# A change to a kernel

A Trainium2 kernel in raw Bass. Each change is traced through the code before it is run; then its result is given, and at the end why.

## The inputs

From the reference program:

~~~python
kernel_name = 'mk_gnn_preln_d4_gnn_r64_111ab1'
~~~

The reference program's inputs, by name, type and shape:

~~~text
x: float32 [100000, 64]
src: int32 [50000]
dst: int32 [50000]
edge_type_16: int32 [50000]
L0_gnn_weight: float32 [16, 64, 64]
L1_gnn_Wl: float32 [3, 64, 64]
L1_gnn_Wr: float32 [3, 64, 64]
L1_gnn_b: float32 [3, 64]
L2_gnn_weight1: float32 [64, 64]
L2_gnn_weight2: float32 [64, 64]
L3_gnn_Wl1: float32 [128, 64]
L3_gnn_bl1: float32 [128]
L3_gnn_Wr1: float32 [128, 64]
L3_gnn_br1: float32 [128]
L3_gnn_att1: float32 [4, 32]
L3_gnn_bias1: float32 [128]
L3_gnn_Wl2: float32 [64, 128]
L3_gnn_bl2: float32 [64]
L3_gnn_Wr2: float32 [64, 128]
L3_gnn_br2: float32 [64]
L3_gnn_att2: float32 [1, 64]
L3_gnn_bias2: float32 [64]
~~~

## The kernel

This version passes the check below. Parts that the changes do not touch are left out, as marked.

~~~python
from contextlib import ExitStack
import numpy as np
import concourse.bass as bass
from concourse import mybir
ALU = mybir.AluOpType
ACT = mybir.ActivationFunctionType
F32 = mybir.dt.float32
F16 = mybir.dt.float16
I32 = mybir.dt.int32
AX_X = mybir.AxisListType.X
P = 128
N = 100000
E = 50000
D = 64
D2 = 2 * D
C = 28
CHUNKS = 14
TURNS = CHUNKS // 2
TILES = C * CHUNKS
# ... lines 20 to 22 left out
PC = 14
PCHUNKS = TILES // PC
# ... lines 25 to 32 left out
HEADS = 4
HI = (N >> 8) + 1
# ... lines 35 to 40 left out
HSLOT = 3 * (HI + 1) + 2 * 256
HCOLS = 4
HTURNS = TILES // (2 * HCOLS)
# ... lines 44 to 46 left out
class Chain:
    def __init__(self, eng, sem):
        self.eng, self.sem, self.n = eng, sem, 0
    def reset(self):
        if self.n:
            self.eng.wait_ge(self.sem, 1)
        self.eng.sem_clear(self.sem)
        self.n = 0
# ... lines 55 to 58 left out
def build_program(nc, x, src, dst, etype, w0, wl, wr, wb, w1, w2, gwl1, gbl1, gwr1, gbr1, gatt1, gbias1,
                  gwl2, gbl2, gwr2, gbr2, gatt2, gbias2, out):
    with ExitStack() as ctx:
        def sb(name, shape, dt=F32):
            return ctx.enter_context(nc.sbuf_tensor(name, shape, dt))
# ... lines 64 to 69 left out
        xsrc, xdst = rows("x_of_src"), rows("x_of_dst")
# ... lines 71 to 82 left out
        node_info = dram("node_info", [P * LOB * HI, 2])
# ... lines 84 to 93 left out
        EE = sb("EE", [P, 3 * HEADS, TILES])
        Ea, Eb, Ec = EE[:, 0:HEADS, :], EE[:, HEADS:2 * HEADS, :], EE[:, 2 * HEADS:, :]
        G = sb("G", [P, 2, C * D])
        XB = sb("XB", [P, 2, C * D])
        HH = sb("HH", [P, 2, C * D2])
        R = sb("R", [P, 2, C * D2])
        O = sb("O", [P, 2, C * D2])
        PG = sb("PG", [P, 2, PC * D])
        AT = sb("AT", [P, 2, 512])
        SX = sb("SX", [P, 2, 1024])
        XC = sb("XC", [P, C * D])
        SQ = sb("SQ", [P, C * D])
        IW = sb("IW", [P, 2, C], I32)
        st = sb("st", [P, 4, C])
        fw = sb("fw", [P, 2, 6, HCOLS])
        info = XC[:, 0:LOB * HI * 2].rearrange("p (l h c) -> p l h c", l=LOB, c=2)
        ident = sb("ident", [P, P])
        iota_h = sb("iota_h", [P, HI + 1], F16)
        relc = sb("relc", [P, RELS // 2])
# ... lines 113 to 118 stand in the diff
        W12 = sb("W12", [P, D])
        WG1 = sb("WG1", [P, 2 * D2])
        WG2 = sb("WG2", [P, D2])
        BS = sb("BS", [1, 3, D])
        BG2 = sb("BG2", [1, D2])
        ATTD = sb("ATTD", [P, HEADS])
        bl1b = sb("bl1b", [P, D2])
        blc = sb("blc", [P, 2])
        bsc = sb("bsc", [P, 4])
        attb2 = sb("attb2", [P, D])
        bias1c = sb("bias1c", [P, 1])
        bias2b = sb("bias2b", [P, D])
        CARRY = sb("CARRY", [P, P])
# ... lines 132 to 137 left out
        def sem(name):
            return ctx.enter_context(nc.semaphore(name))
# ... lines 140 to 152 left out
        s_move, s_place = sem("sort_dma_done"), [sem("records_placed0"), sem("records_placed1")]
        BITS = PAD.bit_length()
        SETUP_ASKS, PASS_ASKS = 3, 2
        g_flat, x_flat = (t.rearrange("p b n -> p (b n)") for t in (G[:], XB[:]))
        record = g_flat[:, 0:4 * TILES].bitcast(I32)
        fields_of = record.rearrange("p (t k) -> p k t", k=4)
        one, zeros, place, as_int = (g_flat[:, (4 + k) * TILES:(5 + k) * TILES] for k in range(4))
        number = x_flat[:, 0:TILES]
        all_sums, before_me, masked = (x_flat[:, TILES + k * P:TILES + (k + 1) * P] for k in range(3))
        few = x_flat[:, TILES + 3 * P:TILES + 3 * P + 8]
        w_record = x_flat[:, TILES + 4 * P:TILES + 4 * P + 4 * C].bitcast(I32)
        w_place = x_flat[:, TILES + 5 * P:TILES + 5 * P + C].bitcast(I32)
# ... lines 165 to 172 stand in the diff
        s_res = [sem("residual_loaded0"), sem("residual_loaded1")]
        s_turned, s_copied = sem("groups_transposed"), sem("transposed_copied")
        s_mult, s_out = sem("groups_multiplied"), sem("products_copied")
        s_ready, s_done = sem("chunk_ready"), sem("chunk_done")
        s_carry = sem("carry_multiplied")
        s_g = [[sem(f"gathered{b}_group{g}") for g in range(GROUPS)] for b in range(2)]
        s_scan = sem("chunk_scanned")
        s_patch, s_patched = sem("patch_rows_gathered"), sem("patch_rows_scattered")
        s_prep, s_lone = sem("prep_step"), sem("lone_xl2_stored")
        s_exp, s_elu = sem("exponentials_made"), sem("elu_made")
        s_sums, s_leaky, s_scored = sem("score_sums_copied"), sem("leaky_made"), sem("groups_scored")
        s_sm = sem("softmax_step")
# ... lines 185 to 205 left out
        def edge_units(v):
            made = [("step0", v), ("back2", v - 3)], [("step1", v - 1), ("sum", v - 1), ("back1", v - 2)], [("step2", v - 2), ("back0", v - 1)]
# ... lines 208 to 220 left out
        ident16, types16 = zeroh[:, 512 - P:], tmp[:].bitcast(F16)[:, 0:TILES]
        INFO = EE[:, 0:2, :].rearrange("p k t -> p (k t)").rearrange("p (t c) -> p t c", c=2)
# ... lines 223 to 229 left out
        flat = [t.rearrange("p b n -> p (b n)") for t in (R[:], O[:], PG[:], fw[:].rearrange("p b f k -> p b (f k)"))]
# ... lines 231 to 239 left out
        NLN = [[flat[1][0:NP_, 5 * NW + (5 * b + k) * NC:5 * NW + (5 * b + k + 1) * NC] for k in range(5)] for b in range(2)]
        def node_units(v):
            made = [("turn", v), ("step0", v - 1), ("step1", v - 2), ("step2", v - 3), ("back", v - 4)]
            return [(stage, w) for stage, w in made if 0 <= w < NGROUPS]
        RSTATS = flat[2][:, 0:6 * C].rearrange("p (c k) -> p c k", k=6)
        RLN = [flat[2][:, (6 + k) * C:(7 + k) * C] for k in range(6)]
        RNORMS = len(NORMS)
        by_feature = lambda t: t.rearrange("p (f t) -> p f t", t=C)
        REST = [by_feature(SQ[:]), by_feature(flat[1][:, 5 * NW + 10 * NC:5 * NW + 10 * NC + CD])]
        NEAR = [G[:, 0, :], G[:, 1, :], HH[:, 0, CD:], HH[:, 1, CD:]]
        NROUNDS = NGROUPS + 4
        NODE_UNITS = [unit for v in range(NROUNDS) for unit in node_units(v)]
# ... lines 252 to 257 stand in the diff
        HOT_T = [XB[:].bitcast(F16)[:, b, 0:HOT_COLS * TILES].rearrange("p (j n) -> p j n", n=TILES) for b in range(2)]
        HOT_AT = [flat[3][:, b * 2 * HOT_COLS:(b + 1) * 2 * HOT_COLS].rearrange("p (f j) -> p f j", f=2) for b in range(2)]
        SRC_P, SRC_T = EE[:, 8, :], EE[:, 9, :]
        MASKED = [SX[:].rearrange("p b n -> p (b n)"), EE[:, 6:, :].rearrange("p k t -> p (k t)")[:, 0:2048]]
        counts, before = {}, {}
        def plan(phase, **adds):
            for name, n in adds.items():
                before[phase, name] = counts.get(name, 0)
                counts[name] = counts.get(name, 0) + n
        plan("prep", patch=16, carry=1, ln=1)
        LAYERS = [f"layer{k}" for k in range(4)]
        for k, layer in enumerate(LAYERS):
            normed = k >= 2
# ... lines 271 to 292 left out
        def chunk(t, c, width):
            return t[:, bass.ds(c * width, width)]
# ... lines 295 to 298 left out
        def paired(eng, turns, body, start=0):
            with eng.Fori(start, turns) as it:
# ... lines 301 to 313 left out
        def _(sp):
# ... lines 315 to 330 left out
                      (bl1b[:], gbl1.partition_broadcast(P)), (blc[:, 0:1], gbl1.unsqueeze(1)), (blc[:, 1:2], gbr1.unsqueeze(1))]
            loads += [(ATTD[h * (D2 // HEADS):(h + 1) * (D2 // HEADS), h:h + 1], gatt1[h].unsqueeze(1)) for h in range(HEADS)]
            loads += [(bsc[r * D:(r + 1) * D, k:k + 1], wb[k].unsqueeze(1)) for r in range(2) for k in range(3)]
            loads += [(bsc[r * D:(r + 1) * D, 3:4], gbias2.unsqueeze(1)) for r in range(2)]
            assert len(loads) == WEIGHT_LOADS
            for to, of in loads:
                sp.dma_start(to, of).then_inc(s_w, 16)
            sp.wait_ge(s_order, 1)
            sp.dma_start(dst_line[1:ROWS + 1, :].rearrange("(p t) o -> p (t o)", t=TILES), dsti[:]).then_inc(s_line, 16)
            sp.dma_start(dst_line[0:1, :], colsi[0:1, NEG:NEG + 1]).then_inc(s_line, 16)
            sp.dma_start(dst_line[ROWS + 1:ROWS + 2, :], colsi[0:1, NEG:NEG + 1]).then_inc(s_line, 16)
            sp.wait_ge(s_line, 48)
            for to, at in ((Ea[:, 0, :], 0), (Ea[:, 1, :], 2)):
# ... lines 344 to 349 stand in the diff
            sp.wait_ge(s_info, 16)
            barrier()
# ... lines 352 to 362 stand in the diff
            for i in range(3):
                load_x(i)
            sp.wait_ge(s_h, 2)
            keep("lone0", lone[0], 0, G[:, 0, :])
            for i in range(CHUNKS + 2):
                now, chained, summed = i + 1, i - 1, i - 2
                if 0 <= summed < CHUNKS:
                    sp.wait_ge(s_lnorm3, 2 * summed + 2)
                    keep("lone3", lone[3], summed, O[:, summed % 2, 0:CD])
                if 0 <= chained < CHUNKS:
                    sp.wait_ge(s_put, UNIT_AT["back0", GROUPS * chained + GROUPS - 1] + 1)
                    keep("lone1", lone[1], chained, HH[:, chained % 2, 0:CD])
                    sp.wait_ge(s_put, UNIT_AT["back1", GROUPS * chained + GROUPS - 1] + 1)
                    keep("lone2", lone[2], chained, HH[:, chained % 2, CD:])
                if 0 <= summed < CHUNKS:
                    sp.wait_ge(s_norm0, 2 * summed + 2)
                    keep("table0", table[0], summed, R[:, summed % 2, CD:])
# ... lines 380 to 389 left out
                if 0 <= chained < CHUNKS:
                    sp.wait_ge(s_added, chained + 1)
                    sp.dma_start(chunk(resid[0], chained, CD), XD).then_inc(s_kept_res, 16)
# ... lines 393 to 402 left out
            def layer_streams(phase, late, stores, finished, c_of=lambda i: i):
# ... lines 404 to 413 left out
                def turn(i, it, b):
                    store(i, it, b)
                    load_late(i + 2, it + 1, b)
                paired(sp, TURNS - 1, turn)
# ... lines 418 to 429 left out
            def layer_program(k, layer):
                normed = k >= 2
                kept = 1 + normed
                def right_in(i, b):
                    sp.dma_start(cut(HH[:, b, :], D2)[:, :, D:], cut(chunk(table[k], i, CD))).then_inc(s_ld[b], 16)
                def residual_in(i, b):
                    sp.dma_start(XB[:, b, :], chunk(resid[k - 2], i, CD)).then_inc(s_res[b], 16)
                def states_out(i, b):
                    sp.dma_start(chunk(table[k + 1], i, CD), O[:, b, 0:CD]).then_inc(s_st[b], 16)
                    if normed:
                        sp.dma_start(chunk(resid[k - 1], i, CD), XB[:, b, :]).then_inc(s_st[b], 16)
                def stored(b, turns):
                    sp.wait_ge(s_st[b], before[layer, "st"] + 16 * kept * turns)
                def body(i, b, last_it, first=False, more=True):
                    sp.wait_ge(s_scan, before[layer, "scan"] + 1 + i)
                    sp.dma_start(chunk(total[k + 1], i, CD), R[:, b, 0:CD]).then_inc(s_tot[b], 16)
# ... lines 446 to 462 left out
                with sp.Fori(0, TURNS - 2) as it:
# ... lines 464 to 479 left out
            def att1_states(i, b):
                sp.dma_start(XB[:, b, :], chunk(table[4], i * (-1) + (CHUNKS - 1), CD)).then_inc(s_ld[b], 16)
            def att1_turn(i, it, b, more=True):
# ... lines 483 to 486 left out
                sp.dma_start(chunk(xl1, i * (-1) + (CHUNKS - 1), 2 * CD), O[:, b, :]).then_inc(s_st[b], 16)
# ... lines 488 to 495 left out
            def load_sums(i, b):
                sp.dma_start(XL[b], chunk(xl1, i, 2 * CD)).then_inc(s_ld[b], 16)
            def sums(i, it, b, more=True):
# ... lines 499 to 502 left out
                sp.dma_start(chunk(total_g1, i, 2 * CD), HH[:, b, :]).then_inc(s_st[b], 16)
                products_out("sum1")(i, b)
                sp.dma_start(chunk(table_l2, i, CD), O[:, b, 0:CD]).then_inc(s_rows[b], 16)
                sp.dma_start(chunk(table_r2, i, CD), O[:, b, CD:]).then_inc(s_rows[b], 16)
# ... lines 507 to 517 left out
            def load_nodes(k):
                sp.dma_start(XN[k % 7], chunk(x_nodes, k, NW)).then_inc(s_xn[k % 7], 16)
            def node_slot(j):
                if 0 <= j - NLAG < NCHUNKS:
                    sp.wait_ge(s_nadd, j - NLAG + 1)
                    sp.dma_start(chunk(out_nodes, j - NLAG, NW), RN[(j - NLAG) % 3]).then_inc(s_nout[(j - NLAG) % 3], 16)
                    if j - NLAG + 7 < NCHUNKS:
                        load_nodes(j - NLAG + 7)
            def dst_rows(i, b):
                sp.dma_start(XB[:, b, :], chunk(table_r2, CHUNKS - 1 - i, CD)).then_inc(s_ld[b], 16)
# ... lines 528 to 531 left out
            for i in range(CHUNKS):
# ... lines 533 to 535 left out
                sp.dma_start(chunk(xl2, CHUNKS - 1 - i, CD), NEAR[i % 4]).then_inc(s_kept_near[i % 4], 16)
# ... lines 537 to 547 left out
            layer_streams(
                "sum2", lambda c, b: [(G[:, b, :], chunk(xl2, c, CD)), (XB[:, b, :], chunk(resid[2], c, CD))],
                lambda c, b: [(chunk(total_g2, c, CD), R[:, b, 0:CD])], scattered)
# ... lines 551 to 554 left out
        def _(pool):
# ... lines 556 to 568 left out
            pool.iota(XC[:, 0:HI + 1].bitcast(I32), pattern=[[1, HI + 1]], base=0, channel_multiplier=0).then_inc(s_const, 1)
            pool.iota(Ea[:, 2, :].bitcast(I32), pattern=[[1, TILES]], base=0, channel_multiplier=TILES).then_inc(s_const, 1)
            pool.memset(PG[:], 0.0).then_inc(s_const, 1)
            def gather(to, table_, idx, bound, signal):
                return pool.indirect_dma_start(to, None, table_, bass.IndirectOffsetOnAxis(ap=idx, axis=0),
# ... lines 574 to 590 left out
            step.reset()
            with pool.If(disorder > 0):
# ... lines 593 to 597 left out
                with pool.Fori(0, BITS) as bit:
                    step.reset()
# ... lines 600 to 613 left out
                    with pool.Fori(0, TURNS) as it:
                        for b in range(2):
                            step.reset()
                            w = 2 * it + b
                            step(pool.tensor_copy(w_record, record[:, bass.ds(w * (4 * C), 4 * C)]))
                            step(pool.tensor_copy(w_place, places[:, bass.ds(w * C, C)]))
                            for j in range(C):
                                pool.indirect_dma_start(sort_rows, bass.IndirectOffsetOnAxis(ap=w_place[:, j:j + 1], axis=0),
                                                        w_record[:, 4 * j:4 * j + 4], None, bounds_check=ROWS - 1,
                                                        oob_is_err=False).then_inc(s_place[b], 16)
                            pool.wait_ge(s_place[b], bit * (TURNS * 16 * C) + it * (16 * C) + 16 * C)
                            settle()
                    pool.dma_start(record, sort_rows.rearrange("(p t) k -> p (t k)", t=TILES)).then_inc(s_move, 16)
                    moved_in_pass(3)
                    pool.drain().then_inc(s_moved, 1)
                step.reset()
            pool.wait_ge(s_order, 1)
            def keep_rows(turn):
                b, to = turn % 2, (xsrc, xdst)[turn // PCHUNKS]
                pool.wait_ge(s_pg[b], 16 * PC * (turn // 2 + 1))
                pool.dma_start(chunk(to, turn % PCHUNKS, PC * D), PG[:, b, :]).then_inc(s_pst[b], 16)
# ... lines 635 to 649 stand in the diff
            pool.wait_ge(s_infog, 16 * TILES)
            gather(PG[:, 0, 0:2], node_info, colsi[:, IX_LASTQ:IX_LASTQ + 1], P * LOB * HI - 1, s_patch)
            pool.iota(EE[:, 3, :].bitcast(I32), pattern=[[1, TILES]], base=0, channel_multiplier=TILES)
            pool.drain().then_inc(s_infoc, 1)
            def after(phase):
                pool.wait_ge(bar, 4 * BAR[phase])
            def gathers(phase, table_, idx, free):
                for i in range(CHUNKS):
                    b = i % 2
                    if i >= 2:
                        free(i, i // 2, b)
                    at = (i if phase in LAYERS else CHUNKS - 1 - i) * C
                    for j in range(C):
                        gather(G[:, b, j * D:(j + 1) * D], table_, idx[:, at + j:at + j + 1], table_.shape[0] - 1, s_g[b][j // G4])
            def scatter(of, table_, idx, bound, signal):
                return pool.indirect_dma_start(table_, bass.IndirectOffsetOnAxis(ap=idx, axis=0), of, None,
# ... lines 666 to 674 left out
            for k, layer in enumerate(LAYERS):
# ... lines 676 to 679 left out
                gather(R[:, 0, 0:D], by_row(total[k + 1]), at_tail, ROWS - 1, s_patch)
# ... lines 681 to 715 left out
            gather(R[:, 0, 0:D], by_row(total_g2), at_tail, ROWS - 1, s_patch)
            gather(XB[:, 0, 0:D], by_row(resid[2]), at_tail, ROWS - 1, s_patch)
            pool.wait_ge(s_sm, SM_STEPS)
            scatter(O[:, 0, 0:D], out, colsi[:, IX_OUT:IX_OUT + 1], N - 1, s_patched)
            pool.wait_ge(s_patched, counts["patched"])
        @block.vector
        def _(dve):
            step = Chain(dve, chv)
            barrier = Barrier(dve)
            cast, tt, ts = dve.tensor_copy, dve.tensor_tensor, dve.tensor_scalar
            def col(k):
                return cols[:, k:k + 1]
            def coli(k):
                return colsi[:, k:k + 1]
# ... lines 730 to 735 stand in the diff
            step(cast(iota_h[:], XC[:, 0:HI + 1].bitcast(I32)))
            step(cast(relc[:], XC[:, 0:RELS // 2].bitcast(I32)))
            step(ts(relc[0:D], relc[0:D], 2.0, None, ALU.mult))
            step(ts(relc[D:P], relc[D:P], 2.0, 1.0, ALU.mult, ALU.add))
            dve.wait_ge(s_in, 16 * 6)
            asked = 0
            def ask(ins):
                nonlocal asked
                asked += 1
                ins.then_inc(s_asked, 1)
            step(cast(number, dsti[:]))
            step(dve.memset(few[:], -1.0))
# ... lines 748 to 757 left out
            step.reset()
            with dve.If(disorder > 0):
# ... lines 760 to 764 left out
                with dve.Fori(0, BITS) as bit:
                    step.reset()
# ... lines 767 to 789 left out
                step.reset()
                for k, to in enumerate((dsti[:], srci[:], tmp[:].bitcast(I32))):
                    step(cast(to, fields_of[:, k + 1, :]))
                step.reset()
# ... lines 794 to 798 left out
            for k, (key, q) in enumerate(((srci, srcq), (dsti, dstq))):
                hi_f, lo_f = EE[:, 3 + 2 * k, :], EE[:, 4 + 2 * k, :]
# ... lines 801 to 807 left out
                step(dve.scalar_tensor_tensor(out=acc_f, in0=scr_f, scalar=float(LOB * HI), in1=hi_f, op0=ALU.mult, op1=ALU.add))
                step(ts(scr_i, key[:], 7, 1, ALU.logical_shift_right, ALU.bitwise_and))
                step(cast(scr_f, scr_i))
                step(dve.scalar_tensor_tensor(out=acc_f, in0=scr_f, scalar=float(HI), in1=acc_f, op0=ALU.mult, op1=ALU.add))
                step(cast(q[:], acc_f))
            step(ts(col(SCR), acc_f[:, TILES - 1:TILES], float(P * LOB * HI - 1), None, ALU.min))
# ... lines 814 to 820 left out
            step(tt(same[:], dst_f, prev_f, ALU.is_equal))
            step(tt(tail[:], dst_f, next_f, ALU.not_equal))
            step(tt(rest[:], dst_f, next_f, ALU.is_equal))
# ... lines 824 to 828 left out
            step(tt(col(WH), col(DF), col(DL), ALU.is_equal))
            step(ts(first_seg[:], dst_f, col(DF), None, ALU.is_equal))
            step(ts(last_seg[:], dst_f, col(DL), None, ALU.is_equal))
# ... lines 832 to 857 left out
            step(cast(EE[:, 7, :], prev_f.bitcast(I32)))
            step(ts(prev_f.bitcast(I32), scr_i, 255, None, ALU.bitwise_and))
            step(cast(EE[:, 8, :], prev_f.bitcast(I32)))
            dve.nop().then_inc(s_cols, 1)
            dve.wait_ge(s_trans, 1)
            step(ts(prod[:, 0:P], PS[:, 0, 0:P], col(DL), None, ALU.is_equal))
# ... lines 864 to 876 left out
            step(dve.memset(prod, 1.0))
            step(dve.tensor_tensor_scan(out=inv_in[:], data0=same[:], data1=prod, initial=0.0, op0=ALU.mult, op1=ALU.add))
            dve.nop().then_inc(s_keys, 1)
            dve.wait_ge(s_trans, 8)
            step(cast(col(CNT_C), PS[:, 3, 0:1]))
            step(dve.scalar_tensor_tensor(out=inv_in[:], in0=first_seg[:], scalar=col(CNT_C), in1=inv_in[:], op0=ALU.mult, op1=ALU.add))
            dve.nop().then_inc(s_keys, 1)
            dve.wait_ge(s_trans, 9)
            step(dve.reciprocal(rs_in[:], rs_in[:]))
            step(dve.reciprocal(inv_in[:], inv_in[:]))
            at_first_tail(col(INV_FT), inv_in[:])
            at_first_tail(col(RSIN_FT), rs_in[:])
            barrier()
            Rh = R[:, :, :].bitcast(F16)
            def hot(b):
                return Rh[:, b, 0:HCOLS * HSLOT].rearrange("p (k s) -> p k s", k=HCOLS)
            with dve.Fori(0, HTURNS) as it:
# ... lines 894 to 909 stand in the diff
            for l in range(LOB):
                step(cast(info[:, l, :, 1], PS[:, l, 0:HI]))
                step(cast(info[:, l, :, 0], PS[:, LOB + l, 0:HI]))
                step(dve.scalar_tensor_tensor(out=info[:, l, :, 0], in0=info[:, l, :, 0], scalar=256.0,
                                              in1=PS[:, 2 * LOB + l, 0:HI], op0=ALU.mult, op1=ALU.add))
            step(dve.memset(INFO, 0.0))
            dve.nop().then_inc(s_bins, 1)
            barrier()
            def norm(x_in, h_out, n, ln, parts=P):
                xc, sq = cut(XC[0:parts, 0:n * D]), cut(SQ[0:parts, 0:n * D])
                mean, var, dev, inv = (st[0:parts, k, 0:n] for k in range(4))
                step(dve.tensor_reduce(mean, cut(x_in), AX_X, ALU.add))
                step(ts(mean, mean, 1.0 / D, None, ALU.mult))
# ... lines 923 to 953 left out
            def scale(name, i):
# ... lines 955 to 958 left out
            def masks(u):
                dve.wait_ge(s_at, u + 1)
                for half in range(2):
                    if u:
                        dve.wait_ge(s_mhalf, 2 * u - 1 + half)
                    for r in range(RELS // 4):
                        last = dve.scalar_tensor_tensor(out=MASKED[half][:, r * 512:(r + 1) * 512], in0=PS[:, 2 + u % 2, :],
                                                        scalar=relc[:, half * (RELS // 4) + r:half * (RELS // 4) + r + 1], in1=AT[:, u % 2, :],
                                                        op0=ALU.is_equal, op1=ALU.mult)
                    last.then_inc(s_mask, 1)
            def sum_messages(i, fs):
                b = i % 2
                if fs.start == 0:
                    dve.wait_ge(s_put, UNIT_AT["sum", GROUPS * i + GROUPS - 1] + 1)
                    if i >= 2:
                        dve.wait_ge(s_kept["table0"][b], 16 * (i // 2))
                last = scans(cut(R[:, b, CD:]), cut(R[:, b, 0:CD]), same[:, i * C:(i + 1) * C], LAST[1 - b], fs)
                if fs.stop == D:
                    step(last)
                    cast(LAST[b], R[:, b, 2 * CD - D:]).then_inc(s_escan, 1)
# ... lines 979 to 981 left out
            def add_x_of_dst(i):
                dve.wait_ge(s_xd, 16 * (i + 1))
                dve.wait_ge(s_escan, i + 1)
                tt(XD, XD, R[:, i % 2, CD:], ALU.add).then_inc(s_added, 1)
            def beside(i, g):
# ... lines 987 to 990 left out
                if g == 1:
                    if 0 <= summed < CHUNKS:
                        scale("table0", summed)
# ... lines 994 to 996 left out
                if g == 2 and now < CHUNKS:
                    scale("h", now)
# ... lines 999 to 1007 left out
                if g == 6:
                    scale("lone3", chained)
# ... lines 1010 to 1016 left out
            scale("h", 0)
            for i in range(CHUNKS + 2):
                step.reset()
# ... lines 1020 to 1023 left out
            step.reset()
# ... lines 1025 to 1027 left out
            step(cast(EE[:, 3, :], EE[:, 3, :].bitcast(I32)))
            step(ts(EE[:, 3, :], EE[:, 3, :], float(ROWS + 1), None, ALU.add))
            step(dve.scalar_tensor_tensor(out=tmp[:], in0=tail_at, scalar=0.0, in1=EE[:, 3, :], op0=ALU.is_equal, op1=ALU.mult))
# ... lines 1031 to 1034 left out
            step(cast(EE[:, 10, :].bitcast(I32), SRC_T))
            step(cast(SRC_P, EE[:, 10, :].bitcast(I32)))
            step(dve.scalar_tensor_tensor(out=SRC_T, in0=SRC_P, scalar=-float(TILES), in1=tmp[:], op0=ALU.mult, op1=ALU.add))
            for limit, op, sign in ((0.0, ALU.is_lt, -1.0), (float(TILES), ALU.is_ge, 1.0)):
                step(ts(EE[:, 10, :], SRC_T, limit, None, op))
                step(dve.scalar_tensor_tensor(out=SRC_P, in0=EE[:, 10, :], scalar=sign, in1=SRC_P, op0=ALU.mult, op1=ALU.add))
                step(dve.scalar_tensor_tensor(out=SRC_T, in0=EE[:, 10, :], scalar=-sign * TILES, in1=SRC_T, op0=ALU.mult, op1=ALU.add))
            step(ts(EE[:, 3, :], tail_at, 0.0, float(2 * ROWS), ALU.is_gt, ALU.mult))
            step(tt(EE[:, 3, :], EE[:, 3, :], tmp[:], ALU.add))
            step(ts(EE[:, 3, :], EE[:, 3, :], float(3 * ROWS - 1), None, ALU.min))
            step(cast(srci[:], EE[:, 3, :]))
            step(cast(EE[:, 2, :], dsti[:]))
            step(ts(tmp[:], tmp[:], float(ROWS), None, ALU.min))
            step(cast(dsti[:], tmp[:]))
            step(tt(EE[:, 2, :], EE[:, 2, :], tail[:], ALU.mult))
            step(dve.scalar_tensor_tensor(out=EE[:, 2, :], in0=rest[:], scalar=FAR, in1=EE[:, 2, :], op0=ALU.mult, op1=ALU.add))
            step(cast(dstq[:], EE[:, 2, :]))
# ... lines 1052 to 1057 left out
            step(ts(cols[:, SCR:SCR + 1], PG[:, 0, 0:1], 1.0, 0.0, ALU.subtract, ALU.max))
# ... lines 1059 to 1073 left out
            def halves(b, n):
                both = cut(HH[:, b, 0:n * D2], D2)
                return both[:, :, 0:D], both[:, :, D:]
            def operands(k, i, b, g):
                some = slice(g * G4, (g + 1) * G4)
                r, (left, right) = cut(R[:, b, 0:CD])[:, some], (half[:, some] for half in halves(b, C))
                factor = over((inv_in if k < 3 else rs_in)[:, bass.ds(i * C + g * G4, G4)], D)
# ... lines 1081 to 1084 left out
            def first_operands(k):
                r, (left, right) = R[:, 0, 0:D], (half[:, 0] for half in halves(0, 1))
# ... lines 1087 to 1117 left out
            for k, layer in enumerate(LAYERS):
                normed = k >= 2
                def rows_of(i, it, b, between=None):
                    step.reset()
                    dve.wait_ge(s_tot[b], before[layer, "tot"] + 16 * (it + 1))
                    step(dve.memset(col(SCR), 0.0))
                    for g in range(GROUPS):
                        dve.wait_ge(s_g[b][g], before[layer, "gath"] + 16 * G4 * (it + 1))
                        if k == 3:
                            some = cut(G[:, b, g * G4 * D:(g + 1) * G4 * D])
                            step(tt(some, some, over(rs_src[:, bass.ds(i * C + g * G4, G4)], D), ALU.mult))
                        for j in range(g * G4, (g + 1) * G4):
                            row_before = R[:, b, (j - 1) * D:j * D] if j else R[:, 1 - b, CD - D:CD]
                            row = dve.scalar_tensor_tensor(out=R[:, b, j * D:(j + 1) * D], in0=row_before, scalar=same[:, bass.ds(i * C + j, 1)],
# ... lines 1132 to 1149 left out
                def source_hots(i):
                    for h in range(2):
                        step(cast(HOT_AT[h], EE[:, 8:10, bass.ds(i * (2 * HOT_COLS) + (k * 2 * HOT_BATCHES + h) * HOT_COLS, HOT_COLS)]))
                        dve.wait_ge(s_counted, i * 2 + (k * 2 * HOT_BATCHES + h + 1))
                        for j in range(HOT_COLS):
                            ts(HOT_P[h][:, j, :], iota_h[:, 0:P], HOT_AT[h][:, 0, j:j + 1], None, ALU.is_equal)
                            last = ts(HOT_T[h][:, j, :], iota_h[:, 0:TILES], HOT_AT[h][:, 1, j:j + 1], None, ALU.is_equal)
                        last.then_inc(s_hot2, 1)
                if k == 2:
# ... lines 1159 to 1161 left out
                    step.reset()
# ... lines 1163 to 1165 left out
                if normed:
                    rows_of(0, 0, 0)
                    def turn(i, it, b, last_it):
                        rows_of(i, it, b, lambda: finish(i - 1, last_it, 1 - b))
                    with dve.Fori(0, TURNS - 1) as it:
                        turn(2 * it + 1, it, 1, it)
                        turn(2 * it + 2, it + 1, 0, it)
                    turn(CHUNKS - 1, TURNS - 1, 1, TURNS - 1)
                    step.reset()
# ... lines 1175 to 1178 left out
                else:
                    def turn(i, it, b):
                        step.reset()
                        source_hots(i)
                        rows_of(i, it, b)
                    paired(dve, TURNS, turn)
                step.reset()
# ... lines 1186 to 1188 left out
                step(tt(R[:, 0, 0:D], R[:, 0, 0:D], PS[:, 3, 0:D], ALU.add))
# ... lines 1190 to 1235 left out
            def spread(phase, i, it, b, to, initial):
                dve.wait_ge(s_ld[b], before[phase, "ld"] + 16 * (it + 1))
                at = bass.ds(back(i) * C, C)
# ... lines 1239 to 1241 left out
            def operands1(i, it, b):
                step.reset()
# ... lines 1244 to 1246 left out
            def scores1(i, it, b):
# ... lines 1248 to 1259 left out
                step(cast(Ea[:, :, bass.ds(back(i) * C, C)].rearrange("p h j -> p j h"), cut(PS[:, 2 + b, 0:C * HEADS], HEADS)))
            operands1(0, 0, 0)
            with dve.Fori(0, TURNS - 1) as it:
# ... lines 1263 to 1269 left out
            step.reset()
# ... lines 1271 to 1273 left out
            def group_sums(i, b, g):
                if g == 0:
                    step.reset()
# ... lines 1277 to 1281 left out
                for j in range(g * G4, (g + 1) * G4):
                    row_before = R[:, b, (j - 1) * D2:j * D2] if j else R[:, 1 - b, (C - 1) * D2:]
                    step(dve.scalar_tensor_tensor(out=R[:, b, j * D2:(j + 1) * D2], in0=row_before, scalar=same[:, i * C + j:i * C + j + 1],
# ... lines 1285 to 1287 left out
                tt(head_rows(HH[:, b, at]), head_rows(R[:, b, at]), per_head(Ec, first), ALU.mult).then_inc(s_ready, 1)
# ... lines 1289 to 1299 left out
            step.reset()
# ... lines 1301 to 1303 left out
            step(tt(cut(R[:, 0, 0:D2], D2 // HEADS), cut(PS[:, 3, 0:D2], D2 // HEADS), over(tz[:, 5, :], D2 // HEADS), ALU.mult))
            tt(HH[:, 0, 0:D2], HH[:, 0, 0:D2], R[:, 0, 0:D2], ALU.add).then_inc(s_ready, 1)
# ... lines 1306 to 1343 left out
            def scores2(i, b):
                step.reset()
# ... lines 1346 to 1375 left out
            step.reset()
# ... lines 1377 to 1383 left out
            def weighted2(i, it, b):
                step.reset()
                dve.wait_ge(s_ld[b], before["sum2", "ld"] + 32 * (it + 1))
                at = bass.ds(i * C, C)
                step(by_parts(cut(G[:, b, :]), cut(G[:, b, :]), over(Eb[:, 0, at], D), ALU.mult))
                scans(cut(R[:, b, 0:CD]), cut(G[:, b, :]), same[:, at], R[:, 1 - b, CD - D:CD], D).then_inc(s_scan, 1)
                dve.wait_ge(s_scan, before["sum2", "scan"] + 1 + i)
                result(R[:, b, 0:CD], O[:, b, 0:CD], XB[:, b, :], C, over(Ec[:, 0, at], D)).then_inc(s_ready, 1)
            paired(dve, TURNS, weighted2)
            step.reset()
# ... lines 1394 to 1396 left out
            step(tt(R[:, 0, 0:D], R[:, 0, 0:D], PS[:, 3, 0:D], ALU.add))
            result(R[:, 0, 0:D], O[:, 0, 0:D], XB[:, 0, 0:D], 1, over(tz[:, 5, 0:1], D)).then_inc(s_sm, 1)
            barrier()
        @block.tensor
        def _(pe):
# ... lines 1402 to 1408 left out
            pe.transpose(PS[:, 1, P:2 * P], SQ[:, D2:2 * D2], ident[:]).then_inc(s_trans, 1)
            for k, c in enumerate((PEN_P, PEN_N, CAP_P, CAP_N)):
                pe.matmul(PS[0:HEADS, 2, k * P:(k + 1) * P], cols[:, c:c + 1].broadcast_to([P, HEADS]), ident[:],
                          start=True, stop=True).then_inc(s_trans, 1)
            pe.wait_ge(s_keys, 2)
            pe.matmul(PS[:, 3, 0:1], CARRY[:], inv_in[:, TILES - 1:TILES], start=True, stop=True).then_inc(s_trans, 1)
            barrier()
            for k in range(3 * LOB):
                pe.matmul(PS[:, k, 0:HI + 1], zeroh[:, 0:P], zeroh[:, 0:HI + 1], start=True, stop=False, skip_group_check=True)
            pe.matmul(PS[:, 6, 0:1], zeroh[:, 0:P], zeroh[:, 0:1], start=True, stop=True).then_inc(s_binned, 2)
            Rh = R[:, :, :].bitcast(F16)
            h1 = HI + 1
            with pe.Fori(0, HTURNS) as it:
# ... lines 1422 to 1427 stand in the diff
                            lo_src = o[:, 3 * h1 + l * P:3 * h1 + (l + 1) * P]
                            lo_dst = o[:, 3 * h1 + 256 + l * P:3 * h1 + 256 + (l + 1) * P]
                            pe.matmul(PS[:, l, 0:h1], lo_src, o[:, 0:h1], start=False, stop=False, skip_group_check=True)
                            pe.matmul(PS[:, LOB + l, 0:h1], lo_dst, o[:, h1:2 * h1], start=False, stop=False, skip_group_check=True)
                            last = pe.matmul(PS[:, 2 * LOB + l, 0:h1], lo_dst, o[:, 2 * h1:3 * h1], start=False, stop=False, skip_group_check=True)
                    last.then_inc(s_binned, 1)
            for k in range(3 * LOB):
                last = pe.matmul(PS[:, k, 0:HI + 1], zeroh[:, 0:P], zeroh[:, 0:HI + 1], start=False, stop=True, skip_group_check=True)
            last.then_inc(s_binned, 1)
            barrier()
            pe.sem_inc(s_mult, AHEAD)
            def spread(u):
                i, g = divmod(u, GROUPS)
# ... lines 1441 to 1462 left out
            def edge_unit(stage, u):
# ... lines 1464 to 1476 left out
                else:
                    if stage == "sum":
# ... lines 1479 to 1508 left out
            def turn(phase, i, b, g, n=G4, freed=None):
# ... lines 1510 to 1521 left out
            def multiply(phase, i, b, g, weights, bias, width, n=G4, to_bank=None, ready=None):
# ... lines 1523 to 1529 left out
                if bias is not None:
                    pe.matmul(cut(PS[:, 6 + k, 0:n * width], width), ones[:], bias.unsqueeze(1).broadcast_to([1, n, width]), start=True, stop=False, skip_group_check=True)
                for q in range(n):
                    last = pe.matmul(PS[:, 6 + k, q * width:(q + 1) * width], AT[:, k, q * P:(q + 1) * P], weights,
                                     start=bias is None and (q == 0 or width == D), stop=width == D, skip_group_check=True)
# ... lines 1535 to 1538 left out
            def products(phase, *how, **more):
                def body(i, it, b):
                    for g in range(GROUPS + 2):
                        if g < GROUPS:
                            turn(phase, i, b, g, freed=more.get("ready"))
# ... lines 1544 to 1546 left out
            def carry(phase, width, at):
                pe.matmul(PS[:, 3, 0:width], CARRY[:], R[:, 1, at - width:at], start=True, stop=True).then_inc(s_carry, 1)
            for k, layer in enumerate(LAYERS):
# ... lines 1550 to 1558 left out
                if k == 0:
                    pe.matmul(PS[:, 0, 0:TILES], zeroh[:, 0:P], iota_h[:, 0:TILES], start=True, stop=False, skip_group_check=True).then_inc(s_counted, AHEAD)
                paired(pe, TURNS, counted if k < 2 else made)
                if k == 1:
                    pe.matmul(PS[:, 0, 0:TILES], zeroh[:, 0:P], iota_h[:, 0:TILES], start=False, stop=True, skip_group_check=True).then_inc(s_counted, 1)
                barrier()
                carry(layer, D, C * D)
                turn(layer, CHUNKS, 0, 0, 1)
# ... lines 1567 to 1586 left out
            def scores1(i, it, b):
                for g in range(GROUPS + 3):
                    if g < GROUPS:
                        turn("att1", i, b, g)
# ... lines 1591 to 1609 left out
            def node_unit(stage, w):
# ... lines 1611 to 1614 left out
                if stage == "turn":
# ... lines 1616 to 1623 left out
                else:
                    which = int(stage[4])
                    pe.wait_ge(s_nput, NODE_AT["turn" if which == 0 else f"step{which - 1}", w] + 1)
# ... lines 1627 to 1631 left out
            for n in range(ALL + 2):
                if n < ALL:
                    if n >= 2 and n % GROUPS < 2:
                        pe.wait_ge(s_elu, n - 1 + AHEAD)
                    turn("sum1", n // GROUPS, n // GROUPS % 2, n % GROUPS, freed=ready)
# ... lines 1637 to 1639 left out
            pe.matmul(PS[:, 3, 0:D2], CARRY[:], R[:, 1, (C - 1) * D2:], start=True, stop=True).then_inc(s_carry, 1)
            turn("sum1", CHUNKS, 0, 0, 1)
            multiply("sum1", CHUNKS, 0, 0, *how, n=1, ready=ready)
            barrier()
            for v in range(NROUNDS):
                for unit in node_units(v):
                    node_unit(*unit)
            barrier()
            softmax(1, 8)
            barrier()
            barrier()
            carry("sum2", D, C * D)
            barrier()
        @block.scalar
        def _(act):
            barrier = Barrier(act)
# ... lines 1656 to 1661 stand in the diff
                act.activation(SQ[0:parts, 0:n * D], XC[0:parts, 0:n * D], ACT.Square).then_inc(s_sq, 1)
            def root(n, ln, parts=P):
                act.wait_ge(s_var, ln)
                act.activation(st[0:parts, 2, 0:n], st[0:parts, 1, 0:n], ACT.Sqrt, bias=epsc[0:parts, :], scale=1.0 / D).then_inc(s_std, 1)
            def norm(n, ln):
                square(n, ln)
                root(n, ln)
            act.sem_inc(s_out, AHEAD)
            def turned(u):
                act.wait_ge(s_turn, u + 1)
                if u >= 2:
                    act.wait_ge(s_mask, 2 * u - 2)
                    act.wait_ge(s_unit, UNIT_AT["step0", u - 2] + 1)
                act.copy(AT[:, u % 2, :], PS[:, u % 2, :]).then_inc(s_at, 1)
            def message_out(u):
                act.wait_ge(s_mhalf, 2 * u + 2)
                if u >= 2:
                    act.wait_ge(s_unit, UNIT_AT["sum", u - 2] + 1)
                act.copy(MSG[u % 2], PS[:, 4, 0:256]).then_inc(s_mcopy, 1)
            def put(stage, u):
# ... lines 1682 to 1684 left out
                if stage[:4] == "step":
                    k = int(stage[4])
                    act.activation(LONE[k][u % 2], of, ACT.Relu if k < 2 else ACT.Identity, bias=bsc[:, k:k + 1]).then_inc(s_put, 1)
                    return
                b, kept = i % 2, {"sum": None, "back0": "lone1", "back1": "lone2", "back2": "lone3"}[stage]
                to = {"sum": R[:, b, 0:CD], "back0": HH[:, b, 0:CD], "back1": HH[:, b, CD:], "back2": O[:, b, 0:CD]}[stage]
# ... lines 1691 to 1696 left out
            def deviation(name, i):
                act.wait_ge(s_vars, NORM_AT[name, i] + 1)
                act.activation(LNS[KIND[name]][2], LNS[KIND[name]][1], ACT.Sqrt, bias=epsc[:], scale=1.0 / D).then_inc(s_devs, 1)
            def normal(name, i, half, of, to, signal):
                inv, shift = LNS[KIND[name]][3:5]
                act.wait_ge(s_scales, NORM_AT[name, i] + 1)
                for j in range(half * C // 2, (half + 1) * C // 2):
                    last = act.activation(to[:, j * D:(j + 1) * D], of[:, j * D:(j + 1) * D], ACT.Relu, bias=shift[:, j:j + 1], scale=inv[:, j:j + 1])
# ... lines 1705 to 1709 left out
            def beside(i, g):
# ... lines 1711 to 1713 left out
                if g in (1, 2) and 0 <= summed < CHUNKS:
                    normal("table0", summed, g - 1, XD, R[:, summed % 2, CD:], s_norm0)
# ... lines 1716 to 1774 left out
            for k, layer in enumerate(LAYERS):
# ... lines 1776 to 1779 left out
                def scaled(i, groups):
                    b = i % 2
                    for g in groups:
                        if g == 0:
                            act.wait_ge(s_ld[b], before[layer, "ld"] + 16 * (i // 2 + 1))
                        for j in range(g * G4, (g + 1) * G4):
                            right = HH[:, b, j * D2 + D:(j + 1) * D2]
                            last = act.activation(right, right, ACT.Copy, scale=rs_dst[:, i * C + j:i * C + j + 1])
# ... lines 1788 to 1790 left out
                def deviations(count, first, n):
                    act.wait_ge(s_vars, normed_at + count)
                    act.activation(RLN[2][:, first:first + n], RLN[1][:, first:first + n], ACT.Sqrt, bias=epsc[:], scale=1.0 / D).then_inc(s_devs, 1)
                def normal_rows(b, first, n):
                    for j in range(first, first + n):
                        last = act.activation(O[:, b, j * D:(j + 1) * D], XB[:, b, j * D:(j + 1) * D], ACT.Relu,
                                              bias=RLN[4][:, j:j + 1], scale=RLN[3][:, j:j + 1])
# ... lines 1798 to 1812 left out
                put = out_rows(ACT.Relu if k < 2 else ACT.Identity, free)
# ... lines 1814 to 1838 left out
            def score_sums(phase, i, b, g):
# ... lines 1840 to 1843 left out
                act.activation(SX[:, k, 0:512], PS[:, k, :], ACT.Identity, bias=blc[:, 0:1]).then_inc(s_sums, 1)
# ... lines 1845 to 1862 left out
            def exponential(phase, i, b, g, n=G4):
# ... lines 1864 to 1867 left out
                act.activation(AT[:, k, 0:n * P], PS[:, 4 + k, 0:n * P], ACT.Relu, bias=bias1c[:])
                act.activation(SX[:, k, 0:n * P], PS[:, 4 + k, 0:n * P], ACT.Exp, bias=bias1c[:]).then_inc(s_exp, 1)
# ... lines 1870 to 1888 left out
            def node_put(stage, w):
# ... lines 1890 to 1892 left out
                if stage == "turn":
# ... lines 1894 to 1898 left out
                else:
                    which = int(stage[4])
                    last = act.activation(NLONE[which][k], PS[:, bank, 0:4 * NP_], ACT.Relu if which < 2 else ACT.Identity,
                                          bias=bsc[:, which:which + 1] if which < 2 else bsc[:, 3:4])
                last.then_inc(s_nput, 1)
            def node_root(k):
                act.wait_ge(s_vars, RNORMS + 2 * (CHUNKS + 1) + k + 1)
                act.activation(NLN[k % 2][2], NLN[k % 2][1], ACT.Sqrt, bias=epsc[0:NP_, :], scale=1.0 / D).then_inc(s_devs, 1)
            def node_half(k, half):
                act.wait_ge(s_scales, RNORMS + 2 * (CHUNKS + 1) + k + 1)
                if k >= 2:
                    act.wait_ge(s_nunit, NODE_AT["turn", 2 * k - 3] + 1)
                for j in range(half * NC // 2, (half + 1) * NC // 2):
                    last = act.activation(HN[k % 2][:, j * D:(j + 1) * D], XN[k % 7][:, j * D:(j + 1) * D], ACT.Relu,
                                          bias=NLN[k % 2][4][:, j:j + 1], scale=NLN[k % 2][3][:, j:j + 1])
# ... lines 1914 to 1958 left out
~~~

## The check

Each version is built for the chip and then run in the instruction-level simulator with its race detector on. The run must end, and the outputs must be finite and agree with the reference within bounds. A version can fail by a data race, a semaphore race, a deadlock, NaN or inf, wrong values, a read of memory that it has not written, or a refusal by the build. The simulator fills memory that was never written with NaN and refuses most reads of bytes that still belong to an earlier tile. The race detector takes semaphore waits and drains, with what follows from them, as order. Queue order serves between TensorE's matmuls and transposes, except in the row-tile case below; on another engine it does not order a compute instruction's write after an earlier compute instruction's read, whatever the distance. It also counts as data races, when nothing orders them, two engines on one PSUM bank and 32-partition quadrant, reads included; two matmuls from different row tiles of one tiling mode into one bank and quadrant; and two Pool instructions in which different Q7 cores both read or both write the same 16 partitions, the cores being counted from each operand's start partition. A wait on an engine's compute instruction covers its earlier compute instructions. Most reads of SBUF or PSUM bytes last written under another tensor's name are refused, padding included.

## Change 1, to the kernel above

~~~diff
--- before.py
+++ after.py
@@ -113,6 +113,7 @@
         ones = sb("ones", [1, P])
         zeroh = sb("zeroh", [P, 512], F16)
         epsc = sb("epsc", [P, 1])
+        onec = sb("onec", [P, 1])
         W0 = sb("W0", [P, RELS // 2, D])
         WD = sb("WD", [P, 3, D])
         WS = sb("WS", [P, 3, D2])
@@ -165,8 +166,10 @@
         places = place.bitcast(I32)
         s_cols = sem("partition_columns_made")
         s_trans = sem("setup_products_made")
+        s_fields, s_far, s_hot_low = sem("bin_fields_cast"), sem("distances_made"), sem("low_one_hots_made")
         s_hot, s_binned, s_bins, s_info = sem("one_hots_made"), sem("one_hots_used"), sem("bins_made"), sem("node_info_stored")
         s_pg, s_pst, s_infog = [sem("x_rows_gathered0"), sem("x_rows_gathered1")], [sem("x_rows_stored0"), sem("x_rows_stored1")], sem("info_gathered")
+        s_pst_sp = [sem("x_rows_stored_by_sp0"), sem("x_rows_stored_by_sp1")]
         s_infoc = sem("info_copied")
         s_xc, s_sq, s_var, s_std = sem("ln_centred"), sem("ln_squared"), sem("ln_variance"), sem("ln_deviation")
         s_ld, s_st = [sem("loaded0"), sem("loaded1")], [sem("stored0"), sem("stored1")]
@@ -252,6 +255,10 @@
         NODE_AT = {unit: n for n, unit in enumerate(NODE_UNITS)}
         BANKS = 8
         FEATS_AT_ONCE = 8
+        SP_KEEPS = range(2, 22)
+        def kept_rows(turn):
+            by_sp = turn in SP_KEEPS
+            return (s_pst_sp if by_sp else s_pst)[turn % 2], 16 * sum((at in SP_KEEPS) == by_sp for at in range(turn % 2, turn + 1, 2))
         HOT_COLS = 7
         HOT_BATCHES = TILES // HOT_COLS // 4
         HOT_P = [SX[:].bitcast(F16)[:, b, 0:HOT_COLS * P].rearrange("p (j n) -> p j n", n=P) for b in range(2)]
@@ -344,6 +351,10 @@
                 sp.dma_start(to.bitcast(I32), dst_line[at:at + ROWS, :].rearrange("(p t) o -> p (t o)", t=TILES)
                              ).then_inc(s_shift, 16)
             barrier()
+            for turn in SP_KEEPS:
+                b = turn % 2
+                sp.wait_ge(s_pg[b], 16 * PC * (turn // 2 + 1))
+                sp.dma_start(chunk(xsrc, turn, PC * D), PG[:, b, :]).then_inc(s_pst_sp[b], 16)
             sp.wait_ge(s_bins, 1)
             sp.dma_start(node_info.rearrange("(p r) c -> p (r c)", p=P), info.rearrange("p l h c -> p (l h c)")
                          ).then_inc(s_info, 16)
@@ -352,11 +363,11 @@
             def load_x(i):
                 k = i % 3
                 for b in range(2):
-                    sp.wait_ge(s_pst[b], 16 * (i + 1))
+                    sp.wait_ge(*kept_rows(2 * i + b))
                 sp.dma_start(XS[k], chunk(xsrc, i, CD)).then_inc(s_x[k], 16)
             def load_xd(i):
                 for b in range(2):
-                    sp.wait_ge(s_pst[b], 16 * (CHUNKS + i + 1))
+                    sp.wait_ge(*kept_rows(PCHUNKS + 2 * i + b))
                 sp.dma_start(XD, chunk(xdst, i, CD)).then_inc(s_xd, 16)
             def keep(name, to, i, of):
                 sp.dma_start(chunk(to, i, CD), of).then_inc(s_kept[name][i % 2], 16)
@@ -635,15 +646,15 @@
             for turn in range(2 * PCHUNKS):
                 b, idx = turn % 2, (srci, dsti)[turn // PCHUNKS]
                 if turn >= 2:
-                    pool.wait_ge(s_pst[b], 16 * (turn // 2))
+                    pool.wait_ge(*kept_rows(turn - 2))
                 for j in range(PC):
                     at = turn % PCHUNKS * PC + j
                     gather(PG[:, b, j * D:(j + 1) * D], x, idx[:, at:at + 1], N - 1, s_pg[b])
-                    if j == PC // 2 and turn:
+                    if j == PC // 2 and turn and turn - 1 not in SP_KEEPS:
                         keep_rows(turn - 1)
             keep_rows(2 * PCHUNKS - 1)
             for b in range(2):
-                pool.wait_ge(s_pst[b], 16 * PCHUNKS)
+                pool.wait_ge(*kept_rows(2 * PCHUNKS - 2 + b))
             pool.wait_ge(s_info, 16)
             for t in range(TILES):
                 gather(INFO[:, t, :], node_info, srcq[:, t:t + 1], P * LOB * HI - 1, s_infog)
@@ -730,6 +741,7 @@
             step(dve.memset(zeroh[:], 0.0))
             step(dve.memset(ones[:], 1.0))
             step(dve.memset(epsc[:], EPS))
+            step(dve.memset(onec[:], 1.0))
             step(dve.memset(HH[:], 0.0))
             step(dve.memset(R[:], 0.0))
             dve.wait_ge(s_const, 5)
@@ -894,16 +906,17 @@
                 for b in range(2):
                     step.reset()
                     dve.wait_ge(s_binned, 2 * it + b + 1)
-                    step(cast(fw[:, b, :, :], EE[:, 3:9, bass.ds((2 * it + b) * HCOLS, HCOLS)]))
+                    cast(fw[:, b, :, :], EE[:, 3:9, bass.ds((2 * it + b) * HCOLS, HCOLS)]).then_inc(s_fields, 1)
+                    dve.wait_ge(s_fields, 2 * it + b + 1)
                     h1 = HI + 1
                     for k in range(HCOLS):
                         sc = [fw[:, b, f, k:k + 1] for f in range(6)]
                         o = hot(b)[:, k, :]
                         ts(o[:, 0:h1], iota_h[:], sc[0], None, ALU.is_equal)
                         ts(o[:, h1:2 * h1], iota_h[:], sc[2], sc[4], ALU.is_equal, ALU.mult)
-                        ts(o[:, 2 * h1:3 * h1], iota_h[:], sc[2], sc[5], ALU.is_equal, ALU.mult)
-                        ts(o[:, 3 * h1:3 * h1 + 256], iota_h[:, 0:256], sc[1], None, ALU.is_equal)
-                        last = ts(o[:, 3 * h1 + 256:], iota_h[:, 0:256], sc[3], None, ALU.is_equal)
+                        last = ts(o[:, 2 * h1:3 * h1], iota_h[:], sc[2], sc[5], ALU.is_equal, ALU.mult)
+                        if k >= HCOLS // 2:
+                            last = ts(o[:, 3 * h1 + 256:], iota_h[:, 0:256], sc[3], None, ALU.is_equal)
                     last.then_inc(s_hot, 1)
             dve.wait_ge(s_binned, 2 * HTURNS + 3)
             step.reset()
@@ -1422,6 +1435,7 @@
                 for b in range(2):
                     hot = Rh[:, b, 0:HCOLS * HSLOT].rearrange("p (k s) -> p k s", k=HCOLS)
                     pe.wait_ge(s_hot, 2 * it + b + 1)
+                    pe.wait_ge(s_hot_low, 2 * it + b + 1)
                     for k in range(HCOLS):
                         o = hot[:, k, :]
                         for l in range(LOB):
@@ -1656,6 +1670,21 @@
             act.wait_ge(s_keys, 3)
             act.activation(rs_in[:], inv_in[:], ACT.Sqrt).then_inc(s_trans, 1)
             barrier()
+            Rh = R[:, :, :].bitcast(F16)
+            low = 3 * (HI + 1)
+            with act.Fori(0, HTURNS) as it:
+                for b in range(2):
+                    hot = Rh[:, b, 0:HCOLS * HSLOT].rearrange("p (k s) -> p k s", k=HCOLS)
+                    act.wait_ge(s_fields, 2 * it + b + 1)
+                    for k in range(HCOLS):
+                        last = act.activation(hot[:, k, low:low + 256], iota_h[:, 0:256], ACT.Abs, bias=fw[:, b, 1, k:k + 1], scale=-1.0)
+                        if k < HCOLS // 2:
+                            last = act.activation(hot[:, k, low + 256:low + 512], iota_h[:, 0:256], ACT.Abs, bias=fw[:, b, 3, k:k + 1], scale=-1.0)
+                    last.then_inc(s_far, 1)
+                    act.wait_ge(s_far, 2 * it + b + 1)
+                    both, one_ = hot[:, 0:HCOLS // 2, low:low + 512], hot[:, HCOLS // 2:, low:low + 256]
+                    act.activation(both, both, ACT.Relu, bias=onec[:], scale=-1.0)
+                    act.activation(one_, one_, ACT.Relu, bias=onec[:], scale=-1.0).then_inc(s_hot_low, 1)
             barrier()
             def square(n, ln, parts=P):
                 act.wait_ge(s_xc, ln)
~~~

### Trace

1. Hunks in order.
 - `onec`, a new [P, 1] F32 tensor.
 - New semaphores `s_fields`, `s_far`, `s_hot_low`, `s_pst_sp[0..1]`.
 - `SP_KEEPS` = turns 2..21, and `kept_rows(turn)`, which gives a semaphore and a value.
 - SP: after its first barrier, a loop stores PG slots to `xsrc`. `load_x` and `load_xd` wait through `kept_rows`.
 - Pool: its turn waits go through `kept_rows`, and the stores of turns 2..21 are dropped.
 - DVE: `onec` memset. In the one-hot loop `step(cast(fw...))` becomes a plain cast on `s_fields`; the `lo_src` one-hots and half of `lo_dst` are removed.
 - PE: a second wait, on `s_hot_low`.
 - ACT: a new loop makes the removed one-hots in R with Abs, then Relu.

2. `onec` and space. It is 4 bytes per partition before padding, so no sum is needed. DVE writes it during setup, and ACT reads it as `bias=onec[:]` after its `barrier()`, which DVE joins after the memset. The name and the order are both settled.

3. `kept_rows` values. PCHUNKS = 392/14 = 28, so turns run 0..55.
 - Turn 0: `(s_pst[0], 16)`. Turn 2: `(s_pst_sp[0], 16)`. Turn 20: `(s_pst_sp[0], 160)`, for 2, 4, ..., 20.
 - Turn 22: `s_pst[0]`, with Pool's turns 0 and 22, gives 32. Turn 54: 0 and 22..54 are 1 + 17 = 18 stores, giving 288.
 - Each semaphore has one issuer.

 Can one slot have two stores in flight on one semaphore, so that a partial count passes? Pool gathers turn t into slot b only after `kept_rows(t-2)`, and the next store of that slot waits for those gathers on `s_pg[b]`. Stores of one slot are therefore serial.

4. Does the SP/Pool exchange cycle? SP at turn 2 waits `s_pg[0] >= 16*14*2 = 448`. Pool's gathers of turn 2 need store 0, which Pool issues in turn 1 at j = 7. Turn 3 needs store 1, issued by Pool in turn 2. Turn 4 needs SP's store 2. At turn 23 Pool issues store 22 itself, while `turn - 1` = 2..21 is skipped. SP reaches `s_bins` only after store 21, and Pool's turns up to 21 do not depend on `s_info`. The exchange moves forward.

 `load_x(0)` waits turns 0 and 1, and `load_x(1)` waits 2 and 3 on SP's own semaphores. For i = 11 the Pool value of turn 22 is 32, which also implies that `s_pg` had passed SP's turns. The reads of `xsrc` are covered for the turns they name.

5. ACT loop against DVE and PE, slots. HI = 391, h1 = 392, HSLOT = 1176 + 512 = 1688, four slots are 6752 fp16, and R's half holds 7168. ACT's low range 1176..1687 splits: `lo_src` for all k; `lo_dst` (1432..1687) on ACT for k = 0, 1 and on DVE for k = 2, 3. The writes are disjoint and together cover every column.

 Reuse of slot b at trip it: DVE waits `s_binned >= 2*it+b+1`. PE adds 2 up front, so that value means batch 2*(it-1)+b is used. DVE's cast follows, then `s_fields`, then ACT. The cast overwrites `fw[b]` after that PE batch, which waited for `s_hot_low` and hence for ACT's reads. The in-place Relu waits `s_far`, whose increment sits on the last Abs. No unordered pair appears.

6. Values. Abs gives |field - n| and Relu gives max(0, 1 - d): 1 at equality and 0 for integer distances of 1 or more, exact in fp16 where it matters, because large distances stay far above 1. The ISA functions take per-partition bias pointers, and the Trainium skill's ScalarE page gives `func(scale * in + bias)`. The operands are legal.

7. The removed `step`. The loop body still begins, for each b, with `step.reset()`. `Chain.reset` reads:
 `if self.n: self.eng.wait_ge(self.sem, 1)`, then `sem_clear`, then `self.n = 0`.
 `self.n` is a Python value, fixed while the body is traced once; the emitted instructions repeat on each of the HTURNS = 392/8 = 49 trips. What is `n` on entry? Just before the loop come `step(dve.reciprocal(rs_in[:], rs_in[:]))`, `step(dve.reciprocal(inv_in[:], inv_in[:]))`, two `at_first_tail(...)` calls, and `barrier()`. No reset is printed between them and the Fori; `Barrier(dve)` receives only the engine, not `step`. So `n` is above 0 at the first traced reset, unless the left-out body of `at_first_tail` ends with a reset. `Chain.__call__` is also left out; that it raises the semaphore and `n` is what the reset's own wait requires.

8. Trace of that body as emitted.
 - b = 0: `n > 0`, so it emits `wait_ge(chv, 1)` and `sem_clear(chv)`; n = 0. The cast no longer goes through `step`, so n stays 0.
 - b = 1: n = 0, so it emits only `sem_clear(chv)`.

 Trip 0: chv still holds counts from the setup steps, so the wait passes; chv becomes 0. The batches run, raising `s_fields`, `s_hot`, `s_hot_low` and `s_binned`, none of which is chv.
 Trip 1, b = 0: `wait_ge(chv, 1)` with chv = 0. Does anything else raise it? `chv` is DVE's chain semaphore, and DVE is stopped at this wait. The loop has no other `step`.

 Before the change, `step(cast(fw...))` raised chv after each clear, so trip 1 met a value of 1. The removed increment leaves its wait behind, and DVE stops there.

9. Consequences. After trip 0, PE waits for `s_hot >= 3`, ACT for `s_fields >= 3`, and SP for `s_bins` after its stores. Pool waits for `s_info`. Nothing frees DVE.

10. Weighing. The SP stores, the slot ordering and the values close. The stale chain wait repeats inside the Fori and is met on the second of 49 trips on every schedule, given a non-zero `n` on entry. That count rests on printed `step` calls with only a left-out helper between. The forecast is a hang of DVE at `wait_ge(chv, 1)`, ahead of any wrong output. The remaining doubt is the unseen helper and chain body.

Verdict before the run: it deadlocks (chance of passing: 14 in 100).

### Result

The version deadlocked.

~~~text
DeadlockException: Deadlock detected!
simulate(): machine quiescent with 13 timeline(s) still parked — deadlock:
  Core 0: DVE waits for an instruction of its own.
  The program has branches, so an instruction said to be still to come may never run.
  Core 0: DVE is stuck at I-14053 (ISA, kernel.py:53): dve_step (Sem101) is 0 and must be >= 1. DVE I-14115 (TensorCopy, kernel.py:924) would add 1, but comes 39 instructions after this wait, on the same engine; 1582 more instructions would add to it.
  Core 0: SP is stuck at I-143 (DMACopy, kernel.py:359): bins_made (Sem142) is 0 and must be >= 1. DVE I-14129 (EventS
~~~

## Trying a fix

Step 8 holds: DVE is stuck at kernel.py:53, where `dve_step` (Sem101) is 0 and must be >= 1; the next increment, I-14115, is 39 instructions later. SP at `bins_made` only follows. One `step.reset()` before the Fori, and none inside, suffices. The message is cut at SP's line.

~~~diff
--- before.py
+++ after.py
@@ -903,7 +903,7 @@
             def hot(b):
                 return Rh[:, b, 0:HCOLS * HSLOT].rearrange("p (k s) -> p k s", k=HCOLS)
+            step.reset()
             with dve.Fori(0, HTURNS) as it:
                 for b in range(2):
-                    step.reset()
                     dve.wait_ge(s_binned, 2 * it + b + 1)
                     cast(fw[:, b, :, :], EE[:, 3:9, bass.ds((2 * it + b) * HCOLS, HCOLS)]).then_inc(s_fields, 1)
~~~

The wait for the setup steps is emitted once, while `chv` still holds their count, and the loop carries no chain wait. `s_fields` orders the cast before its readers, and `s_binned` with `s_hot` and `s_hot_low` guards reuse of `fw` and R. The risk is a second fault hidden by the early stop, in the split PG stores or the ACT one-hots; their counts and values close on the printed lines. Chance of passing: 86 in 100.

The patched version passed the check.

The run confirms that the hang is gone and shows no second fault in the simulator; the patched version was not run on a chip. The patch cures the fault: the wait on the setup's count is now met before the loop. It gives up neither an overlap nor a part of the change. Another place to mend is the cast, which could go through `step` again; whether the same instruction could then also raise `s_fields` is not shown by the printed lines, and no run tried it. No run tested the SP stores or the ACT loop alone.

## Why change 1 failed

A wait emitted from a Python-time count repeats on every trip of a hardware loop. Here a `sem_clear` follows it on every trip, so the semaphore must be raised again between that clear and the next trip's wait. The rule comes from the printed code of `Chain.reset` and from the repetition of the body by `Fori`. Before the change `step(cast(fw[:, b, :, :], ...))` supplied it after each clear. A chip would hang too: the wait is in DVE's own instruction stream and the increment it needs lies behind it.

The trace in hindsight. Steps 7 and 8 decided it, and they hold. The message settles the doubt over `n` on entry, since the wait exists and is not met. That non-zero count had rested on the left-out `at_first_tail` and the left-out part of `Chain`. The message does not print the trip; the second is the likely one.

The counts of step 3 hold: the even turns 22 to 54 are 17, and 18 * 16 = 288. The pass of the patched version agrees with the slot order and the values that steps 4 to 6 found.

To carry over. When an instruction inside a hardware loop stops incrementing a chain semaphore, check every reset in that loop body: a wait emitted from a trace-time count repeats on each trip, and where the semaphore is cleared in the body, an increment must come between the last clear and the next trip's wait.
